# A change to a kernel

A Trainium2 kernel in Tile for eight cores. Each change is traced through the code before it is run; then its result is given, and at the end why.

## The inputs

From the reference program:

~~~python
kernel_name = 'mk_recurrent_d1_jaxref_r2_92911a'
~~~

The reference program's inputs, by name, type and shape, before any split over the cores:

~~~text
L0_attn_x: bfloat16 [4, 1024, 1024]
L0_attn_Wq: bfloat16 [1024, 1024]
L0_attn_Wk: bfloat16 [256, 1024]
L0_attn_Wv: bfloat16 [256, 1024]
L0_attn_Wo: bfloat16 [1024, 1024]
L0_ffn_in_gamma: bfloat16 [1024]
L0_ffn_in_beta: bfloat16 [1024]
L0_ffn_agg_w: bfloat16 [1024, 1024]
L0_ffn_agg_b: bfloat16 [1024]
L0_ffn_pn_gamma: bfloat16 [1024]
L0_ffn_pn_beta: bfloat16 [1024]
L0_ffn_d1_w: bfloat16 [1024, 4096]
L0_ffn_d1_b: bfloat16 [4096]
L0_ffn_d2_w: bfloat16 [4096, 1024]
L0_ffn_d2_b: bfloat16 [1024]
L0_ffn_bc_w: bfloat16 [1024, 1024]
L0_ffn_bc_b: bfloat16 [1024]
L0_ffn_gate_w: bfloat16 [1024, 1024]
L0_ffn_gate_b: bfloat16 [1024]
L0_ffn_out_gamma: bfloat16 [1024]
L0_ffn_out_beta: bfloat16 [1024]
~~~

## The kernel

This version passes the check below. Parts that the changes do not touch are left out, as marked.

~~~python
import numpy as np
import concourse.bass as bass
import concourse.tile as tile
from concourse import bass_isa, mybir
from concourse.masks import make_identity
from concourse.libnrt import (
    PhysicalAddress,
    get_dma_mask_from_physical,
    logical_to_physical_core_id,
)
F32 = mybir.dt.float32
BF16 = mybir.dt.bfloat16
AF = mybir.ActivationFunctionType
OP = mybir.AluOpType
AX = mybir.AxisListType
RED = bass_isa.ReduceOp
ENG = mybir.EngineType
# ... lines 18 to 27 left out
        "L0_ffn_agg_b": ("hbm",),
        "L0_ffn_d1_w": (None, ALL8),
        "L0_ffn_d1_b": (ALL8,),
        "L0_ffn_d2_w": (ALL8, None),
        "L0_ffn_bc_w": (None, "hbm"),
        "L0_ffn_bc_b": ("hbm",),
        "L0_ffn_gate_w": (None, "hbm"),
        "L0_ffn_gate_b": ("hbm",),
        "L0_ffn_out_gamma": ("hbm",),
        "L0_ffn_out_beta": ("hbm",),
    }
def route(arm, rank):
    lg = arm.logical
    dst = logical_to_physical_core_id(lg - lg % 8 + rank, arm.node_id_4, trn_type="TRN2")
    pa = PhysicalAddress.from_phys(dst)
    return pa, get_dma_mask_from_physical(arm.pa.phys, dst)
def bits(mask):
    return bin(mask).count("1")
def pick(mask, n):
    out, got = 0, 0
    for e in range(16):
        if mask >> e & 1 and got < n:
            out |= 1 << e
            got += 1
    return out
def kernel(tc, ins, outs):
    nc = tc.nc
    out = outs[0]
    i = {k.replace("L0_attn_", "").replace("L0_ffn_", ""): v for k, v in ins.items()}
    i = {k: v[:] for k, v in i.items()}
    x = i["x"]
    x = x.rearrange("b t c -> (b t) c")
    V, S, G, T, SP = nc.vector, nc.scalar, nc.gpsimd, nc.tensor, nc.sync
    eye = nc.inline_tensor(
        np.repeat(np.repeat(np.eye(4, dtype=np.float32), 2, axis=0)[:, None, :], 128, axis=1), name="eye4"
    )
    gat = nc.dram_tensor("gat", [4, 1024, 1024], BF16)
    from contextlib import ExitStack
    with ExitStack() as es:
# ... lines 67 to 87 stand in the diff
        xv = x.rearrange("(t p) c -> p t c", p=128)
        wq_n = const.tile([128, 4, 1024], BF16, name="wq_n", tag="natA")
        wk_n = const.tile([128, 1024], BF16, name="wk_n")
        wv_n = const.tile([128, 1024], BF16, name="wv_n")
        wo_n = const.tile([128, 4, 2, 512], BF16, name="wo_n")
        gw = const.tile([128, 8, 512], BF16, name="gw")
        aw = const.tile([128, 8, 512], BF16, name="aw", tag="natB")
        d1 = const.tile([128, 8, 512], BF16, name="d1", tag="d1")
        d2 = const.tile([128, 4, 1024], BF16, name="d2", tag="d2")
        bw = const.tile([128, 8, 512], BF16, name="bw")
        xh = const.tile([128, 8, 512], BF16, name="xh")
        kp = lambda w: w.rearrange("(k p) o -> p k o", p=128)
        gam = const.tile([128, 512], BF16, name="gam")
        bet = const.tile([128, 512], BF16, name="bet")
        rowv = lambda a: a.rearrange("(o f) -> o f", o=1)
        held = []
        def ld(o, in_):
            d = SP.dma_start(out=o, in_=in_)
            if held:
                tc.add_manual_dep(d.ins, held[0].ins.name, mybir.DependencyInfo(mybir.DependencyClass.Sync, mybir.DependencyReason.DATA), reason="keep the DMA queues short for the send")
            return d
        def load(o, in_, n):
            step = 8 // n
            for k in range(0, 8, step):
                ld(o[:, k : k + step], in_[:, k : k + step])
        def ld_x(t):
            ld(xt[:, t, :], xv[:, t, :])
        xr8 = const.tile([8, 128], BF16, name="xr8")
        ld(xr8[:], x[1023, :].rearrange("(k p) -> k p", p=128))
        load(aw[:], kp(i["agg_w"]), 4)
        ld_x(0)
        ld_x(1)
        ld(wk_n[:], i["Wk"])
        ld_x(2)
        ld_x(3)
        ld(wv_n[:], i["Wv"])
        wqv = i["Wq"].rearrange("(o p) c -> p o c", p=128)
        for o in range(4):
            ld(wq_n[:, o, :], wqv[:, o, :])
# ... lines 127 to 132 left out
        def loads3():
# ... lines 134 to 139 left out
            ld(gam[:], rowv(i["out_gamma"]).broadcast_to([128, 512]))
            ld(bet[:], rowv(i["out_beta"]).broadcast_to([128, 512]))
# ... lines 142 to 149 left out
        at = {}
# ... lines 151 to 170 left out
        def ps_s(shape, dt, name):
            return pp.tile(shape, dt, tag="S", bufs=2, name=name)
        def ps_acc(shape, dt, name):
            return pp.tile(shape, dt, tag="acc", bufs=2, name=name)
        def ps_mm(shape, dt, name):
            return pp.tile(shape, dt, tag="mm", bufs=1, name=name)
        alt = {"on": True, "k": 0}
        def ps_b(shape, dt, name):
            alt["k"] ^= 1
            if alt["k"] and (alt["on"] or not chain):
                return (ps_ch if not chain else ps_acc)(shape, dt, name)
            return ps_mm(shape, dt, name)
        def ps_ch(shape, dt, name):
            return pp.tile(shape, dt, tag="ch", bufs=1, name=name)
        prmT = const.tile([128, 48], F32, name="prmT")
        def params():
            ptp = ps_s([128, 48], BF16, "ptp")
# ... lines 188 to 190 left out
        perblk = lambda a, n: a.rearrange("p (k o) -> p k o", o=1).broadcast_to([128, a.shape[1], n])
# ... lines 192 to 201 left out
        def ln_tile(t):
            st = work.tile([128, 2, 6], F32, name="st")
            for k in range(2):
                bn = V.bn_stats(out=st[:, k, :], in_=xt[:, t, k * 512 : k * 512 + 512])
                tc.add_manual_dep(bn.ins, first_ops[0].ins.name, mybir.DependencyInfo(mybir.DependencyClass.NoSync, mybir.DependencyReason.DATA), reason="the chain's start goes first")
            V.bn_aggr(out=mr[:, t, :], in_=st[:])
# ... lines 208 to 210 left out
            V.tensor_scalar(out=xn_t[:], in0=xt[:, t, :], scalar1=mr[:, t, 0:1], scalar2=mr[:, t, 1:2], op0=OP.subtract, op1=OP.mult)
            ps = ps_s([128, 8, 128], BF16, "tps")
# ... lines 213 to 215 left out
        def w_tr(src, dst):
            ps = ps_s([128, 8, 128], BF16, "tps")
# ... lines 218 to 226 left out
        def chain_ln(t2, n, dst, eps, twice=False):
            V.tensor_tensor(out=t2[:, 1], in0=t2[:, 0], in1=t2[:, 0], op=OP.mult)
            ps = ps_ch([128, 16 * n], F32, "cps")
            T.matmul(ps[:], lhsT=inv_n[:], rhs=t2.rearrange("p a k b -> p (a k b)"), start=True, stop=True)
            sm = work.tile([128, 2, n], F32, name=f"sm_{n}")
            V.tensor_reduce(out=sm[:], in_=ps[:].rearrange("p (a k b) -> p a b k", a=2, k=8), axis=AX.X, op=OP.add)
            m2 = work.tile([128, n], F32, name=f"m2_{n}")
            V.tensor_tensor(out=m2[:], in0=sm[:, 0], in1=sm[:, 0], op=OP.mult)
            if twice:
                V.tensor_tensor(out=m2[:], in0=sm[:, 1], in1=m2[:], op=OP.subtract)
                V.tensor_scalar(out=m2[:], in0=m2[:], scalar1=1.0 + eps[1], scalar2=eps[0] * eps[1], op0=OP.mult, op1=OP.add)
# ... lines 238 to 240 left out
            V.tensor_tensor(out=dst, in0=t2[:, 0], in1=sm[:, 0].rearrange("p (o b) -> p o b", o=1).broadcast_to([128, 8, n]), op=OP.subtract)
            return m2
        chain = []
        def stage(gap, cost):
            return lambda f: chain.append((gap, cost, f))
        def stats_mm(t2, n):
            V.tensor_tensor(out=t2[:, 1], in0=t2[:, 0], in1=t2[:, 0], op=OP.mult)
            ps = ps_ch([128, 16 * n], F32, "cps")
            T.matmul(ps[:], lhsT=inv_n[:], rhs=t2.rearrange("p a k b -> p (a k b)"), start=True, stop=True)
            sm = work.tile([128, 2, n], F32, name=f"sm_{n}")
            V.tensor_reduce(out=sm[:], in_=ps[:].rearrange("p (a k b) -> p a b k", a=2, k=8), axis=AX.X, op=OP.add)
            m2 = work.tile([128, n], F32, name=f"m2_{n}")
            V.tensor_tensor(out=m2[:], in0=sm[:, 0], in1=sm[:, 0], op=OP.mult)
            return sm, m2
        bcol = lambda a, k: a.rearrange("p (o b) -> p o b", o=1).broadcast_to([128, k, a.shape[1]])
# ... lines 256 to 261 left out
        def _():
            xps = ps_ch([128, 8], BF16, "xps")
# ... lines 264 to 266 left out
        def _():
            sm, m2 = stats_mm(xl2[:], 1)
            V.tensor_tensor(out=m2[:], in0=sm[:, 1], in1=m2[:], op=OP.subtract)
            V.tensor_scalar(out=m2[:], in0=m2[:], scalar1=1.0 + 1e-6, scalar2=1e-11, op0=OP.mult, op1=OP.add)
# ... lines 271 to 273 left out
            V.scalar_tensor_tensor(out=xz[:], in0=xz[:], scalar=m2[:, 0:1], in1=perblk(P("in_gamma"), 1), op0=OP.mult, op1=OP.mult)
# ... lines 275 to 277 left out
        def _():
            aps = ps_ch([128, 4], F32, "aps")
# ... lines 280 to 285 left out
        def _():
            ats = ps_ch([4, 128], F32, "ats")
            T.transpose(ats[:], asb[:], identf[:])
            V.tensor_copy(out=atb[:], in_=ats[:])
            inc = cc.remote_dma_broadcast_einops(r_agg[:], atb[:], remote_sem=s_agg, repeat="R p f -> S p R f")
            held[:] = [cc.last_trigger]
            loads2()
            held[:] = []
            cc.wait_inc(s_agg, inc, acquire=[r_agg[:]])
# ... lines 295 to 297 left out
        def _():
            tps = ps_ch([128, 8, 4], F32, "thp")
# ... lines 300 to 305 left out
        def chain_step(step):
# ... lines 307 to 310 left out
            def _():
                sm, m2 = stats_mm(th2[:], 4)
                V.tensor_tensor(out=tz[:], in0=th, in1=bcol(sm[:, 0], 8), op=OP.subtract)
                V.tensor_tensor(out=tT[:], in0=tz[:], in1=perblk(P("pn_gamma"), 4), op=OP.mult)
# ... lines 315 to 318 left out
            if step == 0:
                @stage(0.3, 0.8)
                def _():
                    V.tensor_copy(out=pnb[:], in_=P("pn_beta"))
                    fps = ps_s([128, 4], F32, "fps")
# ... lines 324 to 329 left out
            def _():
                hps = ps_ch([128, 4, 4], F32, "hps")
# ... lines 332 to 335 left out
                V.tensor_tensor(out=hs[:], in0=hps[:], in1=bcol(rstd[0][:], 4), op=OP.mult)
# ... lines 337 to 341 left out
            def _():
                ops = ps_ch([128, 8, 4], F32, "ops")
# ... lines 344 to 348 left out
            def _():
                tp2 = ps_ch([32, 128], BF16, "tp2")
                T.transpose(tp2[:], o32[:], ident[:])
                V.tensor_copy(out=ob[:], in_=tp2[:])
                inc = cc.remote_dma_broadcast_einops(r_d2[step][:], ob[:], remote_sem=s_d2[step], repeat="R p f -> S p R f")
                if step == 0:
                    held[:] = [cc.last_trigger]
                    loads3()
                    held[:] = []
                cc.wait_inc(s_d2[step], inc, acquire=[r_d2[step][:]])
            @stage(4.3, 0.3)
            def _():
                rps = ps_ch([128, 8, 4], F32, "rps")
# ... lines 362 to 368 left out
        def _():
            tsel = const.tile([128, 8, 4], F32, name="tsel")
            V.tensor_tensor(out=tsel[:], in0=th, in1=sel[:].rearrange("p (o b) -> p o b", o=1).broadcast_to([128, 8, 4]), op=OP.mult)
            town = const.tile([128, 8], F32, name="town")
            V.tensor_reduce(out=town[:], in_=tsel[:], axis=AX.X, op=OP.add)
            trep = const.tile([128, 8, 128], BF16, name="trep")
            V.tensor_copy(out=trep[:], in_=perblk(town[:], 128))
            bps = ps_ch([128, 512], F32, "bps")
# ... lines 377 to 379 left out
            V.tensor_scalar(out=BCh[:], in0=bps[:], scalar1=0.5, scalar2=None, op0=OP.mult)
# ... lines 381 to 387 left out
        def parts(alloc, mms, done, cost):
            st = {}
            def unit(j):
                if j == 0:
                    st["ps"] = alloc()
                for f in mms[j : j + 3]:
                    f(st["ps"])
                if j + 3 >= len(mms):
                    done(st["ps"])
            return [(cost * min(3, len(mms) - j), lambda j=j: unit(j)) for j in range(0, len(mms), 3)]
        def proj_k(c):
            return parts(
                lambda: ps_b([128, 512], F32, "kps"),
                [lambda ps, k=k: T.matmul(ps[:], lhsT=wkT[:, k, :], rhs=xnT[:, k, c * 512 : c * 512 + 512], start=k == 0, stop=k == 7) for k in range(8)],
                lambda ps: S.copy(out=kT[:, c * 512 : c * 512 + 512], in_=ps[:]), 0.27)
        def proj_v(c):
            def mm(ps, t):
                for k in range(8):
                    T.matmul(ps[:, t], lhsT=xnT[:, k, (c * 4 + t) * 128 : (c * 4 + t) * 128 + 128], rhs=wvT[:, k, :], start=k == 0, stop=k == 7)
            def done(ps):
                S.copy(out=va[:, c * 4 : c * 4 + 4, :, 0:64], in_=ps[:])
                if c == 0:
                    G.tensor_copy(out=vs[0:4], in_=va[0:4, 0])
            return parts(lambda: ps_b([128, 4, 2, 64], F32, "vps"), [lambda ps, t=t: mm(ps, t) for t in range(4)], done, 0.5)
        def proj_q(c, o):
            return parts(
                lambda: ps_b([128, 512], F32, "qps"),
                [lambda ps, k=k: T.matmul(ps[:], lhsT=wqT[:, k, o, :, :].rearrange("p a d -> p (a d)"), rhs=xnT[:, k, c * 512 : c * 512 + 512], start=k == 0, stop=k == 7) for k in range(8)],
                lambda ps: (evac if c == 0 else S.copy)(qT[:, o, c * 512 : c * 512 + 512], ps[:]), 0.27)
        def wq_tr(ob):
            ps = ps_s([128, 8, 128], BF16, "tps")
            for k in range(8):
                T.transpose(ps[:, k, :], wq_n[:, ob, k * 128 : k * 128 + 128], ident[:])
            o0, half = (2 * ob) % 4, ob // 2
            evac(wqT[:, :, o0 : o0 + 2, half, :], ps[:].rearrange("p k (a d) -> p k a d", a=2))
        m_diag = const.tile([128, 128], BF16, name="m_diag")
        G.memset(m_diag[:], 1.0)
        G.affine_select(out=m_diag[:], in_=m_diag[:], pattern=[[1, 128]], compare_op=OP.is_ge, fill=0.0, base=0, channel_multiplier=-1)
# ... lines 426 to 441 stand in the diff
            groups = []
            for s in seg:
                for g in groups:
                    if sum(x[2] for x in g) + s[2] <= 4:
                        g.append(s)
                        break
                else:
                    groups.append([s])
# ... lines 450 to 456 stand in the diff
                n = sum(s[2] for s in grp) * 128
                sc = ps_s([128, 2, 512], F32, "sc")
                pos = 0
                for kb, t0, nt, sink in grp:
                    for e in range(2):
                        T.matmul(sc[:, e, pos : pos + nt * 128], lhsT=kT[e * 64 : e * 64 + 64, kb * 128 : kb * 128 + 128], rhs=qT[e * 64 : e * 64 + 64, o, t0 * 128 : (t0 + nt) * 128], start=True, stop=True)
                    pos += nt * 128
                pt = work.tile([128, 2, 512], BF16, name="pt", bufs=4)
                S.activation(out=pt[:, :, 0:n], in_=sc[:, :, 0:n], func=AF.Exp, scale=0.125)
                def masks():
                    if ("m", id(grp)) in st:
                        return
                    st["m", id(grp)] = True
                    dve(0.4)
                    pos = 0
                    for kb, t0, nt, sink in grp:
                        for t in range(t0, t0 + nt):
                            blk = pt[:, :, pos : pos + 128]
                            m = m_diag if t == kb else m_band0 if kb == 0 else m_band
                            if sink or kb < t < kb + 4:
                                pass
                            elif c >= 1:
                                V.tensor_tensor(out=blk, in0=blk, in1=m[:].rearrange("p (o f) -> p o f", o=1).broadcast_to([128, 2, 128]), op=OP.mult)
                            elif t == kb:
                                G.affine_select(out=blk, in_=blk, pattern=[[0, 2], [1, 128]], compare_op=OP.is_ge, fill=0.0, base=0, channel_multiplier=-1)
                            elif t == kb + 4 and kb == 0:
                                G.tensor_tensor(out=blk, in0=blk, in1=m_band0[:].rearrange("p (o f) -> p o f", o=1).broadcast_to([128, 2, 128]), op=OP.mult)
                            elif t == kb + 4:
                                G.affine_select(out=blk, in_=blk, pattern=[[0, 2], [-1, 128]], compare_op=OP.is_gt, fill=0.0, base=0, channel_multiplier=1)
                            pos += 128
                st["f", id(grp)] = masks
                if clock["man"]:
                    after(0.9, masks)
                else:
                    masks()
# ... lines 492 to 504 stand in the diff
                            T.matmul(acc[:, tt, e, :], lhsT=pt[:, e, pos : pos + 128], rhs=rhs, start=not st["begun"], stop=left[tt] == 0, skip_group_check=True)
                            st["begun"] = True
# ... lines 507 to 518 stand in the diff
                    norm()
            for gi, grp in enumerate(groups):
                n = sum(s[2] for s in grp)
                units.append((0.2 + n * 0.08, lambda grp=grp: scores(grp), 0.1 + n * 0.11, lambda grp=grp, last=gi == len(groups) - 1: values(grp, last)))
            return units
        slow = {}
        sl_m = const.tile([128, 512], F32, name="sl_m")
        sl_x = const.tile([128, 512], F32, name="sl_x")
        sl_b = const.tile([128, 128], F32, name="sl_b")
        def safe_rows(ps, c, t, e):
            if not slow:
                slow["s"] = const.tile([128, 6, 512], F32, name="sl_s", tag="d1")
                slow["p"] = const.tile([128, 6, 512], BF16, name="sl_p", tag="d2")
            sl_s, sl_p = slow["s"], slow["p"]
            kbs = list(range(max(0, t - 4), t + 1)) + ([0] if t >= 5 else [])
            n = len(kbs)
            hd = slice(e * 64, e * 64 + 64)
            low = -3.0e38
            for j, kb in enumerate(kbs):
                T.matmul(ps[:, j % 2, :], lhsT=kT[hd, kb * 128 : kb * 128 + 128], rhs=qT[hd, :, t * 128 : t * 128 + 128], start=True, stop=True)
                blk = sl_s[:, j, :].rearrange("p (o q) -> p o q", o=4)
                if kb == t - 4 == 0 and j == 0:
                    V.tensor_scalar(out=sl_b[:], in0=m_band0[:], scalar1=1.0, scalar2=-low, op0=OP.subtract, op1=OP.mult)
                    V.tensor_tensor(out=blk, in0=ps[:, j % 2, :].rearrange("p (o q) -> p o q", o=4), in1=sl_b[:].rearrange("p (o q) -> p o q", o=1).broadcast_to([128, 4, 128]), op=OP.add)
                    continue
                V.tensor_copy(out=sl_s[:, j, :], in_=ps[:, j % 2, :])
                if j == 5:
                    G.affine_select(out=blk, in_=blk, pattern=[[0, 4], [0, 128]], compare_op=OP.is_ge, fill=low, base=3, channel_multiplier=-1)
                elif kb == t:
                    G.affine_select(out=blk, in_=blk, pattern=[[0, 4], [1, 128]], compare_op=OP.is_ge, fill=low, base=0, channel_multiplier=-1)
                elif kb == t - 4:
                    G.affine_select(out=blk, in_=blk, pattern=[[0, 4], [-1, 128]], compare_op=OP.is_gt, fill=low, base=0, channel_multiplier=1)
            V.tensor_reduce(out=sl_m[:], in_=sl_s[:, 0:n, :].rearrange("p j f -> p f j"), axis=AX.X, op=OP.max)
            G.partition_all_reduce(sl_x[:], sl_m[:], 128, RED.max)
            V.tensor_tensor(out=sl_s[:, 0:n, :], in0=sl_s[:, 0:n, :], in1=sl_x[:].rearrange("p (j f) -> p j f", j=1).broadcast_to([128, n, 512]), op=OP.subtract)
            S.activation(out=sl_p[:, 0:n, :], in_=sl_s[:, 0:n, :], func=AF.Exp, scale=0.125)
            V.tensor_reduce(out=sl_m[:], in_=sl_p[:, 0:n, :].rearrange("p j f -> p f j"), axis=AX.X, op=OP.add)
            G.partition_all_reduce(sl_x[:], sl_m[:], 128, RED.add)
# ... lines 557 to 591 stand in the diff
                pa, mask = route(arm, (arm.logical % 8) ^ 1)
                cc.remote_dma(yo[c][:], yT[c][:], remote_sem=s_y[c], local_sem=sent_y, pid=pa.pnc, routing_id=pa.rid, dma_engine_mask=mask)
                if t is not None:
                    send_arm(arm, t)
            cc.wait_inc(s_y[c], 16, acquire=[yo[c][:]])
        uq = const.tile([128, 2, 8, 512], BF16, name="uq", tag="xt")
        u, xq = uq[:, 0], uq[:, 1]
        st2 = const.tile([128, 8, 2], F32, name="st2")
        sg = u
        def gate(t):
            def done(ps):
                S.activation(out=sg[:, t, :], in_=ps[:], func=AF.Tanh, scale=0.5)
                def vec():
                    dve(0.53)
                    V.tensor_scalar(out=sg[:, t, :], in0=sg[:, t, :], scalar1=1.0, scalar2=None, op0=OP.add)
                    V.tensor_scalar(out=xq[:, t, :], in0=xh[:, t, :], scalar1=mr[:, t, 0:1], scalar2=mr[:, t, 1:2], op0=OP.subtract, op1=OP.mult)
                    clock["gates"] += 1
                if clock["man"]:
                    after(0.8, vec)
                else:
                    vec()
            mms = [lambda ps: T.matmul(ps[:], lhsT=ones_b[:], rhs=gb[:], start=True, stop=False)]
            mms += [lambda ps, k=k: T.matmul(ps[:], lhsT=xnT[:, k, t * 128 : t * 128 + 128], rhs=gw[:, k, :], start=False, stop=k == 7) for k in range(8)]
            return parts(lambda: ps_b([128, 512], F32, "gps"), mms, done, 0.27)
        pair = lambda a: a.rearrange("p (o f) -> p o f", o=1).broadcast_to([128, 2, 512])
        def u_a(t):
            ut = u[:, t : t + 2, :]
            V.tensor_tensor(out=ut, in0=ut, in1=pair(BCh[:]), op=OP.mult)
            V.tensor_tensor(out=ut, in0=ut, in1=xq[:, t : t + 2, :], op=OP.add)
        def u_b(t):
            st = work.tile([128, 6], F32, name="st6")
            V.bn_stats(out=st[:], in_=u[:, t, :])
            V.bn_aggr(out=st2[:, t, :], in_=st[:])
        def stats(c):
            s2 = slice(4 * c, 4 * c + 4)
            for arm in tc.SwitchCoreId([ENG.Pool]):
                pa, mask = route(arm, (arm.logical % 8) ^ 1)
                cc.remote_dma(r_st[c][:], st2[:, s2, :], remote_sem=s_st[c], pid=pa.pnc, routing_id=pa.rid, dma_engine_mask=mask)
        def stats_in(c):
            s2 = slice(4 * c, 4 * c + 4)
            cc.wait_inc(s_st[c], 16, acquire=[r_st[c][:]], expected_ns=5000)
            own, oth = st2[:, s2, :], r_st[c]
            V.tensor_tensor(out=mu[:, s2], in0=own[:, :, 0], in1=oth[:, :, 0], op=OP.add)
            V.tensor_scalar(out=mu[:, s2], in0=mu[:, s2], scalar1=-0.5, scalar2=None, op0=OP.mult)
            V.tensor_tensor(out=df[:, s2], in0=own[:, :, 0], in1=oth[:, :, 0], op=OP.subtract)
            V.tensor_tensor(out=df[:, s2], in0=df[:, s2], in1=df[:, s2], op=OP.mult)
            V.tensor_tensor(out=rs[:, s2], in0=own[:, :, 1], in1=oth[:, :, 1], op=OP.add)
            V.tensor_scalar(out=rs[:, s2], in0=rs[:, s2], scalar1=0.5, scalar2=1e-6, op0=OP.mult, op1=OP.add)
            V.scalar_tensor_tensor(out=rs[:, s2], in0=df[:, s2], scalar=0.25, in1=rs[:, s2], op0=OP.mult, op1=OP.add)
            G.tensor_tensor(out=rs[:, s2], in0=rs[:, s2], in1=nh[:, 0:4], op=OP.pow)
            G.tensor_tensor(out=mu[:, s2], in0=mu[:, s2], in1=rs[:, s2], op=OP.mult)
        mu = const.tile([128, 8], F32, name="mu")
        rs = const.tile([128, 8], F32, name="rs")
        df = const.tile([128, 8], F32, name="df")
        g_tz = {}
        def g_a(t):
            for tt in (t, t + 1):
                V.tensor_scalar(out=u[:, tt, :], in0=u[:, tt, :], scalar1=rs[:, tt : tt + 1], scalar2=mu[:, tt : tt + 1], op0=OP.mult, op1=OP.add)
            ut = u[:, t : t + 2, :]
            V.tensor_tensor(out=ut, in0=ut, in1=pair(gam[:]), op=OP.mult)
        def g_b(t):
            ut = u[:, t : t + 2, :]
            V.tensor_tensor(out=ut, in0=ut, in1=pair(bet[:]), op=OP.add)
            def act():
                g_tz[t] = work.tile([128, 2, 512], BF16, name="tz", bufs=2)
                S.activation(out=g_tz[t][:], in_=ut, func=AF.Tanh)
                slack.insert(0, (clock["t"] + 1.4, 0.94, lambda: g_c(t)))
            after(clock["dv"] - clock["t"] + 0.15, act)
        def g_c(t):
            g_done.add(t)
            ut = u[:, t : t + 2, :]
            V.tensor_scalar(out=g_tz[t][:], in0=g_tz[t][:], scalar1=1.0, scalar2=None, op0=OP.add)
            V.tensor_tensor(out=ut, in0=g_tz[t][:], in1=ut, op=OP.mult)
        osb = const.tile([128, 8, 512], BF16, name="outsb", tag="natB")
        wo_p = const.tile([128, 4, 2, 4, 2, 64], BF16, name="wo_p", tag="natA")
        def wo_copy(ob):
            G.tensor_copy(out=wo_p[:, ob], in_=wo_n[:, ob].rearrange("p s (a o d) -> p s o a d", a=2, d=64))
        def wo_tr(ob):
            ps = ps_b([128, 2, 4, 128], BF16, "wops")
            for s in range(2):
                for o in range(4):
# ... lines 673 to 686 stand in the diff
                lambda ps, s=s, o=o: T.matmul(ps[:], lhsT=(yT if s == 0 else yo)[c][:, o, tt * 128 : tt * 128 + 128], rhs=woT[:, s, o, :], start=s == 0 and o == 0, stop=s == 1 and o == 3)
                for s in range(2) for o in range(4)
            ]
            return parts(alloc, mms, done, 0.27)
        def send_arm(arm, t):
            rows = slice(t * 128, t * 128 + 128)
            src = osb[:, t, :]
            dst = lambda ap, b, h: ap[b, rows, h * 512 : h * 512 + 512]
            r = arm.logical % 8
            if r:
                pa, mask = route(arm, 0)
                cc.remote_dma(dst(gat, r // 2, r % 2), src, remote_sem=s_out[t], local_sem=sent_out, pid=pa.pnc, routing_id=pa.rid, dma_engine_mask=pick(mask, 8))
            else:
                SP.dma_start(out=dst(out, 0, 0), in_=src)
                cc.wait_inc(s_out[t], 56, acquire=[gat[:, rows, :]])
                SP.dma_start(out=dst(out, 0, 1), in_=dst(gat, 0, 1))
                SP.dma_start(out=out[1:4, rows, :], in_=gat[1:4, rows, :])
            if t == 7:
                cc.wait_inc(sent_y, 16 * NC, acquire_for_writing=[a[:] for a in yT], block_collective=True)
                if r:
                    cc.wait_inc(sent_out, 8 * 8, acquire_for_writing=[osb[:]], block_collective=True)
        def send_out(t):
            for arm in tc.SwitchCoreId([ENG.Pool, ENG.SP]):
                send_arm(arm, t)
        COST = {}
        clock = {"t": 0.0, "chain": 0.0, "bc": False, "n": 0, "gates": 0, "u": 0, "dv": 0.0, "man": False}
        pend, later, g_done = [], [], set()
        slack = []
        def dve(cost):
            clock["dv"] = max(clock["dv"], clock["t"]) + cost
        def fill():
            while clock["dv"] <= clock["t"] + 0.2:
                k = next((k for k, q in enumerate(slack) if q[0] <= clock["t"]), None)
                if k is None:
                    return
                _, cost, f = slack.pop(k)
                dve(cost)
                f()
# ... lines 725 to 741 left out
        def after(dt, f):
            at_ = clock["t"] + dt
            k = len(later)
            while k and later[k - 1][0] > at_:
                k -= 1
            later.insert(k, (at_, f))
        def step_chain(most=99):
            while chain and most and clock["chain"] + chain[0][0] <= clock["t"] + 0.35:
                most -= 1
                gap, cost, f = chain.pop(0)
                f()
                clock["t"] += cost
                clock["chain"] = clock["t"]
        manual = ExitStack()
        def run(cost, f, *a):
            step_chain()
            if clock["bc"] and not clock["man"]:
                clock["man"] = True
                manual.enter_context(tc.manual_schedule(engines={ENG.DVE, ENG.Activation}))
            while clock["bc"] and 2 * clock["u"] + 2 <= clock["gates"]:
                push_u(clock["u"])
                clock["u"] += 1
            for q in (later, pend):
                while q and q[0][0] <= clock["t"]:
                    q.pop(0)[1]()
            if clock["man"]:
                fill()
            f(*a)
            clock["t"] += COST.get(clock["n"], cost)
            clock["n"] += 1
        def flush():
            while pend:
                pend.pop(0)[1]()
        def halve():
            V.tensor_scalar(out=gam[:], in0=gam[:], scalar1=0.5, scalar2=None, op0=OP.mult)
            V.tensor_scalar(out=bet[:], in0=bet[:], scalar1=0.5, scalar2=None, op0=OP.mult)
        marked = set()
        def mix(c, work_, carry=(), hold=True, pad=0.0):
            seq, late = [], list(carry)
            for cs, fs, cv, fv in A(c):
                seq.append((cs, fs))
                late.append((cv, fv))
                if len(late) > 2:
                    seq.append(late.pop(0))
# ... lines 786 to 792 stand in the diff
                seq, late = seq + late, []
            total, work_total = sum(q[0] for q in seq), pad + sum(w[0] for ws in work_ for w in ws)
            state = {"done": 0.0}
            def attend():
                q = seq.pop(0)
                run(*q)
                state["done"] += q[0]
            spent = 0.0
            for ws in work_:
                for j, w in enumerate(ws):
                    if w[1] in (y_tr, check_all) and w[2] not in marked:
                        while w[2] not in marked:
                            attend()
                        for _ in range(2):
                            attend()
                    run(*w)
                    spent += w[0]
                    ahead = 0.2 if j == len(ws) - 1 else -0.3
                    while seq and state["done"] < total * spent / work_total + ahead:
                        attend()
            while seq:
                attend()
            return late
        A = lambda c: [u_ for o in range(4) for u_ in attention(c, o)] + []
        wtr = lambda w_n, dst: (0.9, w_tr, lambda k: w_n[:, k * 128 : k * 128 + 128], dst[:])
        def runs(units):
            for w in units:
                run(*w)
        flat = lambda ls: [w for l in ls for w in l]
        with tc.manual_schedule(engines={ENG.PE}):
            for _ in range(4):
                clock["t"] = clock["chain"] + chain[0][0]
                step_chain(1)
            run(1.0, ln_tile, 0)
            run(1.0, ln_tile, 1)
            run(*wtr(wk_n, wkT))
            run(1.0, ln_tile, 2)
            run(1.0, ln_tile, 3)
            run(*wtr(wv_n, wvT))
            runs(proj_k(0))
            runs(proj_v(0))
            for ob in range(4):
                run(0.7, wq_tr, ob)
            for o in range(4):
                runs(proj_q(0, o))
            alt["on"] = False
            first = [[(0.7, ln_tile, t)] for t in range(4, 8)] + [proj_k(1), proj_v(1)]
            q1 = [proj_q(1, o) for o in range(4)]
            gates = [gate(t) for t in range(8)]
            outs_ = [out_proj(t) for t in range(8)]
            one = lambda c, f, *a: [(c, f) + a]
            wt = [one(0.8, wo_tr, ob) for ob in range(4)]
            run(0.0, halve)
            held_ = mix(0, first + gates[0:1])
# ... lines 847 to 874 stand in the diff
~~~

## The check

Each version is built for the chip and then run in the instruction-level simulator with its race detector on. The run must end, and the outputs must be finite and agree with the reference within bounds. A version can fail by a data race, a semaphore race, a deadlock, NaN or inf, wrong values, a read of memory that it has not written, or a refusal by the build. The simulator fills memory that was never written with NaN and refuses most reads of bytes that still belong to an earlier tile. Tile gives a tile its slot at its first write; tiles of one tag take their slots in the order in which the code first writes them, while other ready work may be reordered; a deadlock over slots is found when the kernel is built.

## Change 1, to the kernel above

~~~diff
--- before.py
+++ after.py
@@ -67,21 +67,23 @@
         pool = lambda name, bufs=1: es.enter_context(tc.sbuf_pool(name=name, bufs=bufs))
         const, work = pool("const"), pool("work", 2)
         pp = es.enter_context(tc.psum_pool(name="ps", bufs=1))
-        NC = 4
+        CH = [(0, 1), (2, 3), (4, 5), (6,), (7,)]
+        NC = len(CH)
+        chunk = {t: c for c, ts in enumerate(CH) for t in ts}
         r_agg = const.tile([4, 8, 128], BF16, name="r_agg")
         r_d2 = [const.tile([32, 8, 128], BF16, name=f"r_d2_{k}") for k in range(4)]
-        yo = [const.tile([128, 4, 256], BF16, name=f"yo{c}") for c in range(NC)]
+        yo = [const.tile([128, 4, 128 * len(CH[c])], BF16, name=f"yo{c}") for c in range(NC)]
         r_st = [const.tile([128, 4, 2], F32, name=f"r_st{c}") for c in range(2)]
         cc = es.enter_context(
             tc.collective(
                 replica_groups=GROUPS,
                 shared_outs=[r_agg[:]] + [r[:] for r in r_d2] + [t[:] for t in yo] + [t[:] for t in r_st] + [gat[:]],
-                sems=5 + 2 * NC + 8 + 2,
+                sems=17 + NC,
             )
         )
-        s_agg, s_d2, s_st = cc.sems[0], cc.sems[1:5], cc.sems[5 : 5 + NC]
-        s_y, s_out = cc.sems[5 + NC : 5 + 2 * NC], cc.sems[5 + 2 * NC : 13 + 2 * NC]
-        sent_y, sent_out = cc.sems[13 + 2 * NC], cc.sems[14 + 2 * NC]
+        s_agg, s_d2, s_st = cc.sems[0], cc.sems[1:5], cc.sems[5:7]
+        s_y, s_out = cc.sems[9 : 9 + NC], cc.sems[9 + NC : 17 + NC]
+        sent_y, sent_out = cc.sems[7], cc.sems[8]
         pid = SP.partition_id()
         h = pid & 1
         xt = const.tile([128, 8, 1024], BF16, name="xt", tag="xt")
@@ -426,16 +428,15 @@
         m_band = const.tile([128, 128], BF16, name="m_band")
         G.memset(m_band[:], 1.0)
         G.affine_select(out=m_band[:], in_=m_band[:], pattern=[[-1, 128]], compare_op=OP.is_gt, fill=0.0, base=0, channel_multiplier=1)
-        yn = [const.tile([128, 2, 4, 128], BF16, name=f"yn{c}") for c in range(NC)]
-        yT = [const.tile([128, 4, 256], BF16, name=f"yT{c}") for c in range(NC)]
+        yn = [const.tile([128, len(CH[c]), 4, 128], BF16, name=f"yn{c}") for c in range(NC)]
+        yT = [const.tile([128, 4, 128 * len(CH[c])], BF16, name=f"yT{c}") for c in range(NC)]
         rl = const.tile([128, NC, 4, 4], F32, name="rl")
         def segments(c):
-            t0 = 2 * c
             seg = []
-            for kb in range(max(0, t0 - 4), t0 + 2):
-                qs = [t for t in (t0, t0 + 1) if kb <= t <= kb + 4]
+            for kb in range(max(0, CH[c][0] - 4), CH[c][-1] + 1):
+                qs = [t for t in CH[c] if kb <= t <= kb + 4]
                 seg.append((kb, qs[0], len(qs), False))
-            qs = [t for t in (t0, t0 + 1) if t >= 5]
+            qs = [t for t in CH[c] if t >= 5]
             if qs:
                 seg.append((0, qs[0], len(qs), True))
             seg.sort(key=lambda s: -s[2])
@@ -450,7 +451,7 @@
             return groups
         def attention(c, o):
             groups = segments(c)
-            left = [sum(1 for g in groups for s in g if s[1] <= t < s[1] + s[2]) for t in (2 * c, 2 * c + 1)]
+            left = [sum(1 for g in groups for s in g if s[1] <= t < s[1] + s[2]) for t in CH[c]]
             st = {"begun": False}
             units = []
             def scores(grp):
@@ -492,13 +493,13 @@
                 st[id(grp)] = pt
             def values(grp, last):
                 if not st["begun"]:
-                    st["acc"] = ps_acc([128, 2, 2, 65], F32, "acc")
+                    st["acc"] = ps_acc([128, len(CH[c]), 2, 65], F32, "acc")
                 acc, pt = st["acc"], st[id(grp)]
                 st["f", id(grp)]()
                 pos = 0
                 for kb, t0, nt, sink in grp:
                     for t in range(t0, t0 + nt):
-                        tt = t - 2 * c
+                        tt = t - CH[c][0]
                         left[tt] -= 1
                         for e in range(2):
                             rhs = vs[:, e, :] if sink else va[:, kb, e, :]
@@ -507,12 +508,13 @@
                         pos += 128
                 def norm():
                     dve(0.43)
-                    r = rl[:, c, o, :].rearrange("p (t e) -> p t e", t=2)
+                    nt = len(CH[c])
+                    r = rl[:, c, o, 0 : 2 * nt].rearrange("p (t e) -> p t e", t=nt)
                     V.reciprocal(out=r, in_=acc[:, :, :, 64])
                     V.tensor_tensor(
                         out=yn[c][:, :, o, :].rearrange("p t (e d) -> p t e d", e=2),
                         in0=acc[:, :, :, 0:64],
-                        in1=r.rearrange("p t (e x) -> p t e x", x=1).broadcast_to([128, 2, 2, 64]), op=OP.mult)
+                        in1=r.rearrange("p t (e x) -> p t e x", x=1).broadcast_to([128, nt, 2, 64]), op=OP.mult)
                 if last and clock["man"] and o < 3:
                     after(0.3, norm)
                 elif last:
@@ -557,35 +559,36 @@
             V.reciprocal(out=sl_x[:], in_=sl_x[:])
             for j, kb in enumerate(kbs):
                 T.matmul(ps[hd, 0, :], lhsT=va[:, kb, e, 0:64], rhs=sl_p[:, j, :], start=j == 0, stop=j == n - 1)
-            V.tensor_tensor(out=yT[c][hd, :, (t - 2 * c) * 128 : (t - 2 * c) * 128 + 128], in0=ps[hd, 0, :].rearrange("p (o q) -> p o q", o=4), in1=sl_x[hd, :].rearrange("p (o q) -> p o q", o=4), op=OP.mult)
-        okt = const.tile([128, 2, 64], F32, name="okt")
-        okm = const.tile([128, 4], F32, name="okm")
-        unsafe = const.tile([1, 4], mybir.dt.int32, name="unsafe")
+            V.tensor_tensor(out=yT[c][hd, :, (t - CH[c][0]) * 128 : (t - CH[c][0]) * 128 + 128], in0=ps[hd, 0, :].rearrange("p (o q) -> p o q", o=4), in1=sl_x[hd, :].rearrange("p (o q) -> p o q", o=4), op=OP.mult)
+        okt = const.tile([128, 2, 4, 4], F32, name="okt")
+        okm = const.tile([128, NC], F32, name="okm")
+        unsafe = const.tile([1, NC], mybir.dt.int32, name="unsafe")
         flags = {}
-        def check_rows(c0, c1):
-            n = (c1 - c0) * 16
-            r = rl[:, c0:c1].rearrange("p c o k -> p (c o k)")
-            V.tensor_scalar(out=okt[:, 0, 0:n], in0=r, scalar1=1e20, scalar2=None, op0=OP.is_le)
-            V.scalar_tensor_tensor(out=okt[:, 1, 0:n], in0=r, scalar=1e-30, in1=okt[:, 0, 0:n], op0=OP.is_ge, op1=OP.mult)
-            V.tensor_reduce(out=okm[:, c0 : c0 + 1], in_=okt[:, 1, 0:n], axis=AX.X, op=OP.min)
+        def check_rows(c):
+            n = 2 * len(CH[c])
+            r = rl[:, c, :, 0:n]
+            ok = okt[:, :, :, 0:n]
+            V.tensor_scalar(out=ok[:, 0], in0=r, scalar1=1e20, scalar2=None, op0=OP.is_le)
+            V.scalar_tensor_tensor(out=ok[:, 1], in0=r, scalar=1e-30, in1=ok[:, 0], op0=OP.is_ge, op1=OP.mult)
+            V.tensor_reduce(out=okm[:, c : c + 1], in_=ok[:, 1], axis=AX.XY, op=OP.min)
         def check_all(c0):
-            ps = ps_ch([1, 1], F32, "okps")
+            ps = (ps_mm if alt["k"] and not chain else ps_ch)([1, 1], F32, "okps")
             T.matmul(ps[:], lhsT=okm[:, c0 : c0 + 1], rhs=inv_n[:, 0:1], start=True, stop=True)
             V.tensor_scalar(out=unsafe[:, c0 : c0 + 1], in0=ps[:], scalar1=0.1249, scalar2=None, op0=OP.is_lt)
-        def guard(c0, c1):
-            bad = nc.values_load(unsafe[0:1, c0 : c0 + 1], engines=[ENG.PE, ENG.Activation, ENG.DVE, ENG.Pool], min_val=0, max_val=1)
+        def guard(c):
+            bad = nc.values_load(unsafe[0:1, c : c + 1], engines=[ENG.PE, ENG.Activation, ENG.DVE, ENG.Pool], min_val=0, max_val=1)
             with tc.If(bad > 0):
                 ps = ps_s([128, 2, 512], F32, "slps")
-                for c in range(c0, c1):
-                    for t in (2 * c, 2 * c + 1):
-                        for e in range(2):
-                            safe_rows(ps, c, t, e)
+                for t in CH[c]:
+                    for e in range(2):
+                        safe_rows(ps, c, t, e)
         def y_tr(c):
-            ps = ps_s([128, 4, 2, 128], BF16, "yps")
+            nt = len(CH[c])
+            ps = ps_s([128, 4, nt, 128], BF16, "yps")
             for o in range(4):
-                for t in range(2):
+                for t in range(nt):
                     T.transpose(ps[:, o, t, :], yn[c][:, t, o, :], ident[:])
-            dve(0.6)
+            dve(0.3 * nt)
             V.tensor_copy(out=yT[c][:], in_=ps[:].rearrange("p o t q -> p o (t q)"))
         def y_send(c, t=None):
             for arm in tc.SwitchCoreId([ENG.Pool] if t is None else [ENG.Pool, ENG.SP]):
@@ -673,14 +676,15 @@
                     T.transpose(ps[:, s, o, :], wo_p[:, ob, s, o, :, :].rearrange("p a d -> p (a d)"), ident[:])
             S.copy(out=woT[:, :, :, ob * 128 : ob * 128 + 128], in_=ps[:])
         def out_proj(t):
-            c, tt = t // 2, t % 2
+            c = chunk[t]
+            tt = t - CH[c][0]
             def done(ps):
                 dve(0.94)
                 V.tensor_tensor(out=u[:, t, :], in0=ps[:], in1=u[:, t, :], op=OP.mult)
                 V.tensor_tensor(out=osb[:, t, :], in0=u[:, t, :], in1=xh[:, t, :], op=OP.add)
                 pend.append((clock["t"] + 2.5, lambda: send_out(t)))
             def alloc():
-                while t - tt not in g_done:
+                while t - t % 2 not in g_done:
                     (slack or later).pop(0)[-1]()
                 return ps_b([128, 512], F32, "sps")
             mms = [
@@ -786,7 +790,7 @@
             cv, fv = late[-1]
             def last():
                 fv()
-                check_rows(c, c + 1)
+                check_rows(c)
                 marked.add(c)
             late[-1] = (cv, last)
             if not hold:
@@ -847,28 +851,23 @@
             for ob in range(4):
                 run(0.0, wo_copy, ob)
             with tc.manual_schedule(engines={ENG.Pool}):
-                send = lambda c: [one(0.0, flush), one(0.5, guard, c, c + 1), one(0.0, y_send, c)]
+                send = lambda c: [one(0.0, flush), one(0.5, guard, c), one(0.0, y_send, c)]
                 held_ = mix(1, gates[1:2] + [one(0.6, y_tr, 0)] + gates[2:3] + [one(0.1, check_all, 0)] + gates[3:4] + send(0) + gates[4:8] + [wt[0], q1[0], wt[1], q1[1], wt[2], q1[2], wt[3]], held_)
                 while chain:
                     clock["t"] = max(clock["t"], clock["chain"] + chain[0][0])
                     step_chain()
                 held_ = mix(2, [one(0.1, check_all, 1), one(0.6, y_tr, 1), outs_[0], q1[3]] + send(1) + [outs_[1], outs_[2]], held_)
-                mix(3, [one(0.1, check_all, 2), one(0.6, y_tr, 2), outs_[3]] + send(2) + [outs_[4]], held_, False, 1.5)
-                run(*outs_[5][0])
-                run(*outs_[5][1])
-                run(0.1, check_all, 3)
-                run(0.6, y_tr, 3)
+                held_ = mix(3, [one(0.1, check_all, 2), one(0.6, y_tr, 2), outs_[3]] + send(2) + [outs_[4]], held_)
+                mix(4, [one(0.1, check_all, 3), one(0.4, y_tr, 3)] + send(3) + [outs_[5]], held_, False, 0.5)
+                run(*outs_[6][0])
+                run(*outs_[6][1])
+                run(0.1, check_all, 4)
+                run(0.4, y_tr, 4)
                 run(0.0, flush)
-                run(*outs_[5][2])
-                run(0.5, guard, 3, 4)
-                run(0.0, y_send, 3)
+                run(*outs_[6][2])
+                run(0.5, guard, 4)
+                run(0.0, y_send, 4)
                 flush()
-                tail = outs_[6] + outs_[7]
-                run(*tail[0])
-                run(*tail[3])
-                run(*tail[1])
-                run(*tail[2])
-                run(*tail[4])
-                run(*tail[5])
+                runs(outs_[7])
                 flush()
                 manual.close()
~~~

### Trace

1. The hunks in order.
 - Setup: `CH` holds five chunks, NC=5, `chunk` maps tile to chunk; `yo[c]` becomes [128,4,128·len]; the semaphores become 17+NC and are renumbered.
 - Tiles: `yn`, `yT` sized per chunk; `rl` is [128,5,4,4]; `segments` uses `CH[c]`.
 - `attention`: `left`, the `acc` shape, `tt`, and the `rl` slice in `norm`.
 - `safe_rows`, `okt` [128,2,4,4], `okm`/`unsafe` with NC columns, `check_rows` with `AX.XY`, `check_all` choosing tag mm or ch, `guard(c)`, and `y_tr` with `nt`.
 - `out_proj`: `c`, `tt` and the `g_done` key.
 - `mix`: the `check_rows(c)` call. Schedule: a fifth mix and a new tail.

2. Semaphores. The total is 17+5=22. s_agg takes 0, s_d2 1..4, s_st 5..6, sent_y 7, sent_out 8, s_y 9..13, s_out 14..21. The ranges are disjoint and end at 22. The old total of 23 gave s_st four entries; `stats` indexes only `r_st` of two, so two suffice. `cc.wait_inc(sent_y, 16 * NC` now expects 80. The sends come from `send(0)`, `send(1)`, `send(2)`, `send(3)` and the tail's `y_send, 4`: five times 16 is 80. The one wait is for the full sum, so the Trainium skill's warning about intermediate values of a shared DMA semaphore does not bite. Each `s_y[c]` is used once, with a wait for 16.

3. Space. `yn` was 4·2048=8192 bytes per partition and is now 3·2048+2·1024=8192; `yT` and `yo` balance the same way. `rl` grows by 64 bytes and `okt` shrinks by 384. In PSUM `acc` is 1040 or 520 bytes, within a bank; `yps` is 2048 or 1024 bytes in an S slot of 4096. No tag grows.

4. Segments by hand. c=0: kb 0 serves tiles 0,1 and kb 1 serves tile 1. c=2: kb 0 serves only t=4, kb 1..4 serve both, kb 5 serves 5, and the sink serves 5, as before. c=3: `range(2, 7)` gives five one-tile segments plus sink (0,6,1,True); six in all, grouped 4 and 2. c=4: kb 3..7 plus the sink, again 4 and 2. No `qs` is empty, since each kb lies within 4 below a member. `left` is [6] and ends at 0. In chunks 3 and 4 the masks take `m_diag` for t==kb, `m_band` for kb=t−4, and nothing for the sink.

5. Accumulation. Only the first matmul per `acc` has `start=not st["begun"]` true; of the others, the first on each further column group finds clear bits and overwrites, as the Trainium skill describes for groups sharing a bank with disjoint columns, and the later ones on the same columns accumulate. With one tile and two heads, head 1's first matmul overwrites columns 65..129. All columns are written before `norm`.

6. Can `check_rows` read `rl` before a deferred norm has written it? `after(0.3, norm)` applies for o<3. With eight units in chunk 3 the order ends v5, v6, v7; v5 closes o=2 and v7 closes o=3 and calls `check_rows`. v5 costs 0.1+2·0.11=0.32, so at `run` of v6 the clock is past t+0.3, and `while q and q[0][0] <= clock["t"]` emits the norm first. Held over into mix(4), v6 and v7 come later still. For c=3,4 only `0:n` with n=2 is read, exactly what `0 : 2 * nt` wrote; columns 2..3 stay unwritten and unread.

7. Shapes in `check_rows`: `r` is [128,4,n], `ok[:, 0]` and `ok[:, 1]` match, and the output `okm[:, c : c + 1]` is [128,1]. The reduction over both free dims yields one value per partition, all on VectorE in SBUF. The Trainium skill does not say how `AX.XY` treats the output's shape; one value per partition is what is written. In `norm`, r is [128,nt,2], `acc[:, :, :, 64]` is the same, and the broadcast is [128,nt,2,64] against `yn` [128,nt,2,64].

8. Can the one-slot tags mm and ch deadlock? PE is in manual order. In the tail, `outs_[6][0]` opens a tile that stays open until `outs_[6][2]`, while `check_all` 4 takes another. The chain is empty by then. `ps_b` flips `alt["k"]`: k=1 gives ch, and then `ps_mm if alt["k"] and not chain` gives mm; k=0 gives mm, and `check_all` gets ch. They always differ. The other slot's former user, `outs_[5]`, had its `done` emitted inside mix(4). `outs_[7]` then flips onto the `check_all` slot, already read by its `tensor_scalar`.

9. During the chain, could `ps_b` hold mm with k=1 and the chain empty before `check_all` takes mm? In `mix`, each `ws` runs to its end with only attention units between, so no projection is open at a `check_all`; a finished mm tile has its evacuation already emitted. That is a serial wait, not a cycle.

10. The marks. mix(3) now holds, so chunk 3's last values travel in `held_`. mix(4) builds s0, carry0, s1, carry1 and so on; carry1 runs `marked.add(3)`. `check_all` 3 pulls four units, then two more, from a sequence of 2+16=18. No pop from an empty list. mix(4) with hold False empties its late list, so `okm[:, 4]` and `yn[4]` are complete before the tail.

11. Readers of `yT`/`yo`. outs 4 and 5 use chunk 2, after `send(2)`. outs_[6] uses chunk 3, tt=0, columns 0..127, after `send(3)`. outs_[7] uses chunk 4, after the tail's `y_send`. `while t - t % 2 not in g_done` keeps pairs 4 and 6, equal to the old key. The body of `push_u` is left out, so its queue contents are not printed; gates and their order are unaltered.

12. Crossed waits between cores. Pool on rank 0 waits in `send_out(t)` for the others' tile t, which needs rank 0's chunk of t. Each `flush` sends tiles whose chunk was sent earlier in the same program order, e.g. tiles 4 or 5 before `y_send` 4. Tile 6 is appended by `outs_[6][2]`, after the flush, and goes out at the `flush()` after `y_send` 4. Every core has this order, so no circle forms.

13. Guard. `unsafe[0:1, c : c + 1]` is written by `check_all(c)` before each guard: 3 in mix(4), 4 in the tail. With `okm` all ones, the arithmetic is the same per column as before. In the branch, `(t - CH[c][0]) * 128` gives 0 for tiles 6 and 7, inside `yT` of width 128.

14. Weighing. No fault was found. The riskiest new access is the tail's `check_all` 4 while `outs_[6]` is open; `(ps_mm if alt["k"] and not chain else ps_ch)` closes it. Next is the two-axis reduction, whose builder rules are unseen. The forecast is that the version passes.

Verdict before the run: it passes the check (chance of passing: 87 in 100).

### Result

The version passed the check.

## Why change 1 passed

A near version deadlocked:

~~~text
concourse.bass_interp.DeadlockException: Deadlock detected!
Tile okps_9951 (needed by I-9952, InstMatmult from kernel.py::576) is waiting for a slot of tag 'ch' of pool 'ps' (bufs=1); all of that tag's slots are held by sps_9944.
If the tiles on a line above must be live at the same time, raise bufs= for their tag or give some of them another tag.
Core 0, ins I-9953, InstTensorScalarPtr from kernel.py::577 deadlocked waiting for instruction I-9952, InstMatmult from kernel.py::576 to complete in instruction I-9953
Core 0, ins I-9955, InstMatmult from kernel.py::590 deadlocked waiting for instruction I-9952, InstMatmult from kernel.py::576 to start in instruction I-9955
[cut]
~~~

From that version to this one:

~~~diff
--- before.py
+++ after.py
@@ -573,5 +573,5 @@
             V.tensor_reduce(out=okm[:, c : c + 1], in_=ok[:, 1], axis=AX.XY, op=OP.min)
         def check_all(c0):
-            ps = ps_ch([1, 1], F32, "okps")
+            ps = (ps_mm if alt["k"] and not chain else ps_ch)([1, 1], F32, "okps")
             T.matmul(ps[:], lhsT=okm[:, c0 : c0 + 1], rhs=inv_n[:, 0:1], start=True, stop=True)
             V.tensor_scalar(out=unsafe[:, c0 : c0 + 1], in0=ps[:], scalar1=0.1249, scalar2=None, op0=OP.is_lt)
~~~

The weakest place is the tail. `run(*outs_[6][0])` and `run(*outs_[6][1])` leave an `sps` tile half accumulated, and `check_all` 4 then asks for another PSUM tile before `outs_[6][2]` finishes the first. The tags `ch` and `mm` each have `bufs=1`.

`ps_b` flips `alt["k"]` at each call. The printed schedule makes 6 calls for chunk 0's projections, 2 for `proj_k(1)` and `proj_v(1)`, 4 for `q1`, 8 for gates and 4 for `wo_tr`, 24 in all. `outs_[0]` is written before `q1[3]`, but all 24 calls and six `out_proj` tiles stand before `outs_[6]`. `outs_[6]` is therefore call 31, so `alt["k"]` is 1 and, with the chain empty, its tile takes `ch`. The changed `check_all` then takes `mm`.

The near version always took `ch`. Its message says `okps_9951` waits for `ch`, held by `sps_9944`. The six ids between them fit the six matmuls of the first two `outs_[6]` units. PE is in manual order, so the third unit, which would free the slot, stands behind I-9952.

In the kernel before the change the open tile was `outs_[5]`, call 30, on `mm`, so a fixed `ps_ch` was safe. The deciding rule, one slot per tag in written order, comes from the code and the message.

On a chip. No chip run of this version is shown, and a pass in the simulator leaves that open.

The trace in hindsight. The forecast was right. Step 8 decided it: it saw that `outs_[6]` stays open and that the tag choice in `check_all`, with the chain empty at both calls, avoids the tag last handed out by `ps_b`. It covered both parities without counting to call 31.

Step 12 is false: "Pool on rank 0 waits in `send_out(t)`". `cc.wait_inc(s_out[t], 56, acquire=[gat[:, rows, :]])` holds no engine; the later SP DMAs that read `gat` wait for the count. Of the others, only rank 1 needs rank 0's chunk, since `y_send` goes to the core numbered `(arm.logical % 8) ^ 1`. Step 9's "only attention units between" is too narrow: `run` also emits chain stages and queued callbacks, but the printed ones do not call `ps_b`.

The pass settles for the simulator the doubt in step 7 about the output's shape under `AX.XY` and the doubt about the left-out body of `push_u` in step 11.

To carry over. When a schedule leaves an accumulation tile open across another allocation and tags with `bufs=1` alternate by a call counter, recount the calls after adding or moving a unit, and check that the inner tile's tag differs from the open one's.
